# A change to a kernel

A Trainium2 kernel in Tile for eight cores. Each change is traced through the code before it is run; then its result is given, and at the end why.

## The inputs

From the reference program:

~~~python
kernel_name = 'mk_seq_postln_d1_jaxref_r8_0f6d5a'
~~~

The reference program's inputs, by name, type and shape, before any split over the cores:

~~~text
L0_attn_x: bfloat16 [2, 1024, 512]
L0_attn_Wq: bfloat16 [512, 512]
L0_attn_Wk: bfloat16 [512, 128]
L0_attn_Wv: bfloat16 [512, 128]
L0_attn_Wo: bfloat16 [512, 512]
L0_ffn_gate_w: bfloat16 [16, 512]
L0_ffn_w_gate_up: bfloat16 [16, 256, 512]
L0_ffn_w_down: bfloat16 [16, 512, 128]
L0_ffn_shared_w_gate_up: bfloat16 [1024, 512]
L0_ffn_shared_w_down: bfloat16 [512, 512]
~~~

## The kernel

This version passes the check below.

~~~python
import numpy as np
import ml_dtypes
from contextlib import ExitStack
import concourse.bass as bass
from concourse import mybir
AX = mybir.AxisListType.X
BF = mybir.dt.bfloat16
F16 = mybir.dt.float16
F32 = mybir.dt.float32
E = mybir.EngineType
ACTF = mybir.ActivationFunctionType
ALU = mybir.AluOpType
PSUM = bass.MemoryType.PSUM
ALL = ("core_a", "core_b", "hbm")
GROUPS = [list(range(8))]
S = 1024
D = 512
EPS = 1e-5
QK_SCALE = 0.125
EXP_SCALE = 0.25 / QK_SCALE**2
MAX_SCORE = 80.0
def input_shard_spec():
    return {
        "L0_attn_x": ("core_a", None, None),
        "L0_ffn_w_gate_up": (ALL, None, None),
        "L0_ffn_w_down": (ALL, None, None),
        "L0_ffn_shared_w_gate_up": (ALL, None),
        "L0_ffn_shared_w_down": (ALL, None),
    }
def _tables():
    inv = 1.0 / 10000.0 ** (np.arange(0, 16, 2, dtype=np.float64) / 16)
    ang = np.arange(S, dtype=np.float64)[None, :] * inv[:, None]
    cos, sin = np.cos(ang), np.sin(ang)
    tab = np.zeros((32, S), np.float64)
    for d in range(16):
        tab[d] = cos[d // 2]
        tab[16 + d] = sin[d // 2] * (1.0 if d % 2 == 0 else -1.0)
    tab = (np.tile(tab, (4, 1)) * QK_SCALE).astype(np.float16)
    p = np.arange(128)[:, None]
    i = np.arange(32)[None, :]
    per = []
    for c in range(4):
        mask = np.where(p <= 4 * i + c, 0.0, -1e30).astype(ml_dtypes.bfloat16).view(np.float16)
        per.append(np.concatenate([tab[:, 256 * c : 256 * c + 256], tab[:, c::4], mask], 1))
    ident = np.eye(128)
    perm = np.zeros((128, 128))
    for j in range(4):
        for d in range(16):
            perm[32 * j + d, 32 * j + d] = 1
            perm[32 * j + 16 + (d ^ 1), 32 * j + d] = 1
            perm[32 * j + (d ^ 1), 32 * j + 16 + d] = 1
            perm[32 * j + 16 + d, 32 * j + 16 + d] = 1
    groups = np.repeat(np.eye(4), 32, 0)
    cst = np.concatenate([ident, perm, groups], 1).astype(ml_dtypes.bfloat16)
    return np.ascontiguousarray(np.stack(per)), cst
def kernel(tc, ins, outs):
    nc = tc.nc
    x, Wq, Wk, Wv, Wo = (ins["L0_attn_" + n] for n in ("x", "Wq", "Wk", "Wv", "Wo"))
    gate_w, wgu, wd, sgu, sd = (
        ins["L0_ffn_" + n] for n in ("gate_w", "w_gate_up", "w_down", "shared_w_gate_up", "shared_w_down")
    )
    out = outs[0]
    per, cst = _tables()
    per_d = nc.inline_tensor(per, name="per_c")
    cst_d = nc.inline_tensor(cst, name="cst_c")
    pid = nc.partition_id()
    c = pid % 4
    ab = pid // 4
    with ExitStack() as st:
        const = st.enter_context(tc.tile_pool(name="const", bufs=1))
        att = st.enter_context(tc.tile_pool(name="att", bufs=1))
        early = st.enter_context(tc.tile_pool(name="early", bufs=1))
        first_cm = tc.tile_pool(name="first", bufs=1, reuse_waits="tile")
        first = first_cm.__enter__()
        misc = st.enter_context(tc.tile_pool(name="misc", bufs=2, space=PSUM))
        ybank = st.enter_context(tc.tile_pool(name="ybank", bufs=1, space=PSUM))
        start_cm = tc.tile_pool(name="start", bufs=5, space=PSUM, reuse_waits="tile")
        startp = start_cm.__enter__()
        st.enter_context(tc.manual_schedule(engines={E.PE, E.Pool, E.DVE, E.Activation}))
        def mt(shape, dt=F32):
            return misc.tile(shape, dt, tag="m", name="m")
        def ps_tile(shape, dt=F32):
            return startp.tile(shape, dt, tag="p", name="p")
        kg = [const.tile([128, 8, 256], F16, name=f"kg{G}") for G in range(2)]
        vg = const.tile([128, 8, 256], F16, name="vg")
        gs = const.tile([128, 8, 768], BF, name="gs")
        ge = [const.tile([128, 8, 1536], BF, name=f"ge{e}") for e in range(2)]
        every = [const.tile([128, 8, D], BF, name="ev0")] + [
            const.tile([128, 8, D // 2], BF, name=f"ev{h}") for h in (1, 2)
        ]
        shared = [kg[0], vg, kg[1], gs, *ge, *every]
        cc = st.enter_context(
            tc.collective(replica_groups=GROUPS, shared_outs=[t[:] for t in shared], sems=9)
        )
        def allgather(n, src):
            dst = shared[n]
            inc = cc.remote_dma_broadcast_einops(
                dst[:], src, remote_sem=cc.sems[n], repeat="R p f -> S p R f"
            )
            cc.wait_inc(cc.sems[n], inc, acquire=[dst[:]])
        cs = const.tile([128, 260], BF, name="cs")
        nc.scalar.dma_start(out=cs[:], in_=cst_d[:, :])
        ident, perm, groups = cs[:, 0:128], cs[:, 128:256], cs[:, 256:260]
        wk = first.tile([128, 4, 128], BF, name="wk")
        xk = first.tile([128, 2, D], BF, name="xk")
        nc.sync.dma_start(
            out=xk[:], in_=x[0, :, :].rearrange("(c b p) h -> c p b h", c=4, p=128)[bass.ds(c, 1)].squeeze(0)
        )
        nc.sync.dma_start(out=wk[:], in_=Wk[:, :].rearrange("(k p) n -> p k n", p=128))
        wv = first.tile([128, 4, 128], BF, name="wv")
        nc.sync.dma_start(out=wv[:], in_=Wv[:, :].rearrange("(k p) n -> p k n", p=128))
        pc = const.tile([128, 544], F16, name="pc")
        nc.sync.dma_start(out=pc[:], in_=per_d[:, :, :][bass.ds(c, 1)].squeeze(0))
        tk, tq, mk = pc[:, 0:256], pc[:, 256:512], pc[:, 512:544].bitcast(BF)
        wq = [first.tile([128, 4, 256], BF, name=f"wq{G}") for G in range(2)]
        def load_wq(G):
            nc.sync.dma_start(
                out=wq[G][:], in_=Wq[:, 256 * G : 256 * G + 256].rearrange("(k p) n -> p k n", p=128)
            )
        load_wq(0)
        xo = const.tile([128, 2, D], BF, name="xo")
        nc.sync.dma_start(
            out=xo[:], in_=x[0, :, :].rearrange("(t p c) h -> c p t h", c=4, p=128)[bass.ds(c, 1)].squeeze(0)
        )
        load_wq(1)
        sgu_n = early.tile([128, D], BF, name="sgu_n")
        nc.sync.dma_start(out=sgu_n[:], in_=sgu[:, :])
        sd_n = early.tile([64, D], BF, name="sd_n")
        nc.sync.dma_start(out=sd_n[:], in_=sd[:, :])
        zz = const.tile([128, 512], BF, name="zz")
        nc.vector.memset(zz[:], 0.0)
        pw = const.tile([128, 1], F32, name="pw")
        nc.gpsimd.memset(pw[:], -0.5)
        vaug = const.tile([128, 8, 8, 32], F16, name="vaug")
        nc.gpsimd.memset(vaug[:, :, :, 16:17], 1.0)
        KT = [att.tile([128, 4, S], F16, name=f"KT{G}") for G in range(2)]
        QT = [att.tile([128, 4, 256], F16, name=f"QT{G}") for G in range(2)]
        ptz = {off: att.tile([128, 16, 128], BF, name=f"ptz{off}") for off in (32, 64, 96)}
        for G, eng in ((0, nc.vector), (1, nc.gpsimd)):
            eng.memset(KT[G][:].rearrange("p j k -> p (j k)").bitcast(F32), 0.0)
        for off in ptz:
            nc.gpsimd.memset(ptz[off][:, :, 0:off], 0.0)
        def spin(n, alloc=ps_tile, w=256):
            ps = alloc([128, 512])
            for _ in range(n):
                nc.tensor.matmul(ps[:, 0:w], zz[:, 0:128], zz[:, 0:w], start=True, stop=True)
        spin(8, w=512)
        wkd = first.tile([128, 32, 2, 16], BF, name="wkd")
        wqd = first.tile([128, 32, 2, 16, 4], BF, name="wqd")
        wkd_v = wkd[:].rearrange("p (k G j) s d -> p k G (j s d)", k=4, G=2)
        wqd_v = wqd[:].rearrange("p (k G j) s d e -> p k G e (j s d)", k=4, G=2)
        for s_, eng in ((0, nc.vector.tensor_copy), (1, nc.scalar.copy)):
            eng(wkd[:, :, s_, :], wk[:].rearrange("p k (g d) -> p (k g) d", d=16))
        wqd_g = wqd[:].rearrange("p (k G j) s d e -> p G s k j d e", k=4, G=2)
        wq_g = [w[:].rearrange("p k (j e d) -> p k j d e", j=4, e=4) for w in wq]
        def dup_q(eng, G, s_, ks=range(4)):
            for k in ks:
                eng(wqd_g[:, G, s_, k], wq_g[G][:, k])
        def xposes(dst, src, engs):
            for b, eng in enumerate(engs):
                ps = ps_tile([128, 4, 128], BF)
                for k in range(4):
                    nc.tensor.transpose(ps[:, k, :], src[:, b, 128 * k : 128 * k + 128], ident)
                eng(dst[:, :, 128 * b : 128 * b + 128], ps[:])
        xkT = first.tile([128, 4, 256], BF, name="xkT")
        xposes(xkT, xk, [nc.vector.tensor_copy] * 2)
        spin(3)
        kab = first.tile([128, 2, 256], F16, name="kab")
        km = [first.tile([128, 256], F16, name=f"km{G}") for G in range(2)]
        vm = first.tile([128, 256], F16, name="vm")
        dup_q(nc.scalar.copy, 0, 1)
        def own_keys(G):
            ps = ps_tile([128, 256])
            for k in range(4):
                nc.tensor.matmul(ps[:], wkd_v[:, k, G], xkT[:, k, :], start=k == 0, stop=k == 3)
            nc.vector.tensor_mul(kab[:, G], ps[:], tk)
        def pair(G, eng):
            ps = ps_tile([128, 256])
            nc.tensor.matmul(ps[:], perm, kab[:, G], start=True, stop=True)
            eng(km[G][:], ps[:])
        own_keys(0)
        spin(4)
        dup_q(nc.vector.tensor_copy, 0, 0, (0,))
        pair(0, nc.vector.tensor_copy)
        own_keys(1)
        dup_q(nc.vector.tensor_copy, 0, 0, (1, 2, 3))
        xoT = first.tile([128, 4, 256], BF, name="xoT")
        xposes(xoT, xo, (nc.vector.tensor_copy, nc.scalar.copy))
        psv = ps_tile([128, 2, 128])
        for b in range(2):
            for k in range(4):
                nc.tensor.matmul(
                    psv[:, b, :], xkT[:, k, 128 * b : 128 * b + 128], wv[:, k, :], start=k == 0, stop=k == 3
                )
        nc.scalar.copy(vm[:], psv[:].rearrange("p b n -> p (b n)"))
        pair(1, nc.scalar.copy)
        allgather(0, km[0][:])
        allgather(1, vm[:])
        allgather(2, km[1][:])
        gu_n = early.tile([128, 4, D], BF, name="gu_n")
        nc.scalar.dma_start(out=gu_n[:], in_=wgu[:, :, :].rearrange("e (b p) h -> p (e b) h", p=128))
        wd_n = early.tile([128, 8, 128], BF, name="wd_n")
        nc.scalar.dma_start(out=wd_n[:], in_=wd[:, :, :].rearrange("e (b p) i -> p (e b) i", p=128))
        gw_n = early.tile([16, D], BF, name="gw_n")
        nc.scalar.dma_start(out=gw_n[:], in_=gate_w[:, :])
        wo = const.tile([128, 4, D], BF, name="wo")
        nc.scalar.dma_start(out=wo[:], in_=Wo[:, :].rearrange("(k p) n -> p k n", p=128))
        def keys(G, eng, js):
            src = kg[G][:].rearrange("p (a r) f -> p a r f", a=2)
            for j in js:
                rows = slice(32 * j, 32 * j + 32)
                eng(
                    KT[G][rows, j, :].rearrange("p (r t) -> p r t", r=4),
                    src[rows, bass.ds(ab, 1)].squeeze(1),
                )
        def queries(G, alloc):
            w = 1 if G == 0 else 2
            for e in range(4):
                if e % w == 0:
                    ps = alloc([128, w, 256])
                for k in range(4):
                    nc.tensor.matmul(ps[:, e % w, :], wqd_v[:, k, G, e], xoT[:, k, :], start=k == 0, stop=k == 3)
                if e % w == 0 and w == 2:
                    yield
                    continue
                nc.vector.tensor_mul(
                    QT[G][:, e + 1 - w : e + 1, :], ps[:], tq.unsqueeze(1).to_broadcast([128, w, 256])
                )
                yield
        q0 = queries(0, ps_tile)
        next(q0)
        next(q0)
        keys(0, nc.vector.tensor_copy, (0, 1))
        keys(0, nc.gpsimd.tensor_copy, (3,))
        keys(0, nc.scalar.copy, (2,))
        dup_q(nc.scalar.copy, 1, 1)
        for _ in q0:
            pass
        dup_q(nc.vector.tensor_copy, 1, 0)
        vgb = vg[:].rearrange("p (a r) f -> p a r f", a=2)[:, bass.ds(ab, 1)].squeeze(1)
        vgb = vgb.rearrange("p r (b g d) -> p (r b) g d", b=2, g=8)
        nc.vector.tensor_copy(vaug[:, :, :, 0:16], vgb)
        idf = const.tile([128, 128], F32, name="idf")
        nc.gpsimd.tensor_copy(idf[:], ident)
        ident16 = const.tile([128, 128], F16, name="ident16")
        nc.gpsimd.tensor_copy(ident16[:], ident)
        me = [early.tile([128, 1536], BF, name=f"me{e}") for e in range(2)]
        gT = const.tile([128, 4, 16], F32, name="gT")
        def expert_chunks():
            ms = early.tile([128, 768], BF, name="ms")
            ps = mt([128, 768], BF)
            for k in range(4):
                nc.tensor.transpose(ps[:, 128 * k : 128 * k + 128], sgu_n[:, 128 * k : 128 * k + 128], ident)
            for s in range(4):
                nc.tensor.transpose(
                    ps[:, 512 + 64 * s : 576 + 64 * s], sd_n[:, 128 * s : 128 * s + 128], ident[0:64, 0:64]
                )
            nc.vector.tensor_copy(ms[:], ps[:])
            allgather(3, ms[:])
            yield
            for e in range(2):
                ps = mt([128, 4, 2, 128], BF)
                for k in range(4):
                    for b in range(2):
                        nc.tensor.transpose(ps[:, k, b, :], gu_n[:, 2 * e + b, 128 * k : 128 * k + 128], ident)
                    if k == 1:
                        yield
                nc.vector.tensor_copy(me[e][:, 0:1024], ps[:].rearrange("p k b i -> p (k b i)"))
                yield
                ps = mt([128, 512], BF)
                for b in range(4):
                    nc.tensor.transpose(ps[:, 128 * b : 128 * b + 128], wd_n[:, 4 * e + b, :], ident)
                nc.vector.tensor_copy(me[e][:, 1024:1536], ps[:])
                allgather(4 + e, me[e][:])
                yield
            ps = mt([128, 4, 16], BF)
            for k in range(4):
                nc.tensor.transpose(ps[:, k, :], gw_n[:, 128 * k : 128 * k + 128], ident[0:16, 0:16])
            nc.vector.tensor_copy(gT[:], ps[:])
            yield
        sgu_g = gs[:, :, 0:512].rearrange("p r (k i) -> p r k i", k=4)
        sd_g = gs[:, :, 512:768].rearrange("p r (s h) -> p s r h", s=4)
        gu_g = [g[:, :, 0:1024].rearrange("p r (k i) -> p r k i", k=4) for g in ge]
        wd_g = [g[:, :, 1024:1536] for g in ge]
        start_cm.__exit__(None, None, None)
        def units(half):
            if half == 0:
                return [(half, G, kbs) for G in range(2) for kbs in ((0,), (1,), (2, 3))]
            return [(half, G, kbs) for G in range(2) for kbs in ((0,), (1,), (2,), (3,), (4,), (5,), (6, 7))]
        on = [att.tile([128, 2, 16, 16], F16, name=f"on{h}") for h in range(2)]
        class Attn:
            def __init__(self, spool, pvpool):
                self.spool, self.pvpool = spool, pvpool
                self.pts = {}
            @staticmethod
            def geom(u):
                half, G, kbs = u
                pos = 0
                for kb in kbs:
                    off = max(0, 32 * kb - 128 * half)
                    yield kb, off, 128 - off, 32 * kb >= 128 * half, pos
                    pos += 4 * (128 - off)
            def scores(self, u, jp):
                half, G, kbs = u
                sp = self.spool.tile([128, 2, 512], F32, name="sp")
                def cols(a, pos, n):
                    return sp[:, a, pos : pos + 4 * n].rearrange("p (e n) -> p e n", e=4)
                blocks = list(self.geom(u))
                for a in range(2):
                    todo = [(kb, off, n, diag, pos, m) for m in (0, 1) for kb, off, n, diag, pos in blocks if diag or not m]
                    for x_, (kb, off, n, diag, pos, m) in enumerate(todo):
                        flags = dict(start=x_ == 0, stop=x_ == len(todo) - 1)
                        if m:
                            nc.tensor.matmul(
                                cols(a, pos, n)[:, :, 0:32], ident, mk.unsqueeze(1).to_broadcast([128, 4, 32]), **flags
                            )
                        else:
                            nc.tensor.matmul(
                                cols(a, pos, n),
                                KT[G][:, 2 * jp + a, 128 * kb : 128 * kb + 128],
                                QT[G][:, :, 128 * half + off : 128 * half + 128],
                                **flags,
                            )
                for kb, off, n, diag, pos in self.geom(u):
                    w = pos + 4 * n
                    if jp == 0:
                        self.pts[u, kb] = ptz[off] if off else att.tile([128, 16, 128], BF, name="pt", tag="pt", bufs=3)
                    nc.scalar.activation(
                        self.pts[u, kb][:, 8 * jp : 8 * jp + 8, off:128].rearrange("p (a e) n -> p a e n", a=2),
                        sp[:, :, pos:w].rearrange("p a (e n) -> p a e n", e=4),
                        ACTF.Exp,
                        scale=EXP_SCALE,
                    )
            def values(self, u):
                half, G, kbs = u
                if kbs[0] == 0:
                    self.pv = self.pvpool.tile([128, 16, 32], F32, name="pv")
                last = kbs[-1] == (3 if half == 0 else 7)
                for kb, off, n, diag, pos in self.geom(u):
                    pt = self.pts[u, kb]
                    for j in range(4):
                        for e in range(4):
                            nc.tensor.matmul(
                                self.pv[:, 4 * j + e, 0:17],
                                pt[:, 4 * j + e, :],
                                vaug[:, kb, 4 * G + j, 0:17],
                                start=kb == 0 and j == 0 and e == 0,
                                stop=last and kb == kbs[-1] and j == 3 and e == 3,
                            )
                if last:
                    rs = att.tile([128, 16], F32, name="rs", bufs=2)
                    nc.vector.reciprocal(rs[:], self.pv[:, :, 16])
                    nc.vector.tensor_mul(
                        on[half][:, G], self.pv[:, :, 0:16], rs[:].unsqueeze(2).to_broadcast([128, 16, 16])
                    )
        def layernorm(dst, src, lo=0, hi=None):
            stt = work.tile([128, 6], F32, name="stt")
            nc.vector.bn_stats(stt[:], src)
            mv = work.tile([128, 2], F32, name="mv")
            nc.vector.bn_aggr(mv[:], stt[:])
            rstd = work.tile([128, 1], F32, name="rstd")
            nc.gpsimd.tensor_scalar_add(rstd[:], mv[:, 1:2], EPS)
            nc.gpsimd.tensor_tensor(rstd[:], rstd[:], pw[:], ALU.pow)
            def apply():
                for d, s in zip(dst, [src] if len(dst) == 1 else [src[:, 0:256], src[:, 256:512]]):
                    nc.vector.tensor_scalar(d, s, mv[:, 0:1], rstd[:], ALU.subtract, ALU.mult)
            return apply
        class Post:
            def __init__(self, half, alloc):
                self.half, self.alloc = half, alloc
            def flip(self):
                of = on[self.half][:].rearrange("p G h d -> p (G h d)")
                ps = self.alloc([128, 4, 128], F16)
                idh = ident16[:]
                for k in range(4):
                    nc.tensor.transpose(ps[:, k, :], of[:, 128 * k : 128 * k + 128], idh)
                oT = work.tile([128, 4, 128], F16, name="oT")
                (nc.scalar.copy if self.half else nc.vector.tensor_copy)(oT[:], ps[:])
                self.oT = oT
            def proj(self):
                ps = self.alloc([128, 512], F32)
                for k in range(4):
                    nc.tensor.matmul(ps[:], self.oT[:, k, :], wo[:, k, :], start=k == 0, stop=k == 3)
                r = work.tile([128, 512], F32, name="r", tag="r")
                nc.vector.tensor_add(r[:], ps[:], xo[:, self.half, :])
                self.x1 = work.tile([128, 512], F32, name="x1")
                self.ln = layernorm([self.x1[:]], r[:])
            def xT(self):
                ps = self.alloc([128, 4, 128], F32)
                for k in range(4):
                    nc.tensor.transpose(ps[:, k, :], self.x1[:, 128 * k : 128 * k + 128], idf[:])
                self.x1T = work.tile([128, 4, 128], F16, name="x1T")
                x1Tf = self.x1Tf = work.tile([128, 4, 128], F32, name="x1Tf", bufs=1)
                if self.half:
                    nc.scalar.copy(self.x1T[:], ps[:])
                    nc.vector.tensor_copy(x1Tf[:], ps[:])
                else:
                    nc.vector.tensor_copy(x1Tf[:], ps[:])
                    nc.vector.tensor_copy(self.x1T[:], x1Tf[:])
            def route(self):
                lg = self.alloc([128, 16], F32)
                for k in range(4):
                    nc.tensor.matmul(lg[:], self.x1Tf[:, k, :], gT[:, k, :], start=k == 0, stop=k == 3)
                l = work.tile([128, 16], F32, name="l")
                nc.vector.tensor_copy(l[:], lg[:])
                m8 = work.tile([128, 8], F32, name="m8")
                nc.vector.max(m8[:], l[:])
                nm = work.tile([128, 1], F32, name="nm")
                nc.vector.tensor_scalar_mul(nm[:], m8[:, 0:1], -1.0)
                p = work.tile([128, 16], F32, name="p")
                nc.scalar.activation(p[:], l[:], ACTF.Exp, bias=nm[:])
                self.rt = l, m8, p
            def route2(self):
                l, m8, p = self.rt
                pm = work.tile([128, 16], F32, name="pm")
                den = work.tile([128, 1], F32, name="den")
                nc.vector.scalar_tensor_tensor(
                    pm[:], l[:], m8[:, 1:2], p[:], ALU.is_ge, ALU.mult, accum_out=den[:]
                )
                rd = work.tile([128, 1], F32, name="rd")
                nc.vector.reciprocal(rd[:], den[:])
                self.cb = work.tile([128, 16], BF, name="cb")
                nc.vector.tensor_scalar(self.cb[:], pm[:], rd[:], 0.5, ALU.mult, ALU.mult)
            def cT(self):
                ps = self.alloc([16, 128], BF)
                nc.tensor.transpose(ps[:], self.cb[:], ident)
                self.cbT = work.tile([16, 128], BF, name="cbT")
                nc.vector.tensor_copy(self.cbT[:], ps[:])
                self.cw = work.tile([128, 2, 8, 128], BF, name="cw")
            def cwb(self, q):
                ps = self.alloc([128, 4, 128], F32)
                for i in range(4):
                    e = 2 * (4 * (q % 2) + i) + q // 2
                    nc.tensor.matmul(ps[:, i, :], ident[0:16, e : e + 1].to_broadcast([16, 128]), self.cbT[:], start=True, stop=True)
                (nc.scalar.copy if self.half else nc.vector.tensor_copy)(self.cw[:, q // 2, 4 * (q % 2) : 4 * (q % 2) + 4, :], ps[:])
        class Ffn:
            def __init__(self, post, gpool, ypool):
                self.post, self.gpool, self.ypool = post, gpool, ypool
                self.gu = []
                self.deep = False
            def gate_up(self, batch, which, q):
                if q == 0:
                    self.gu = self.gu[:which] + [self.gpool()]
                dst = self.gu[which]
                for k in range(4):
                    if batch == 0:
                        lw = sgu_g[:, 4 * which + q, k, :]
                    else:
                        lw = gu_g[(batch - 1) // 2][:, 4 * ((batch - 1) % 2) + q, k, 128 * which : 128 * which + 128]
                    nc.tensor.matmul(
                        dst[:, 128 * q : 128 * q + 128], lw, self.post.x1T[:, k, :], start=k == 0, stop=k == 3
                    )
                if which == 1 and q == 1:
                    self.s2 = work.tile([128, 512], BF, name="s2")
                    nc.vector.scalar_tensor_tensor(self.s2[:], self.th[:], 1.0, self.gu[0], ALU.add, ALU.mult)
                    if batch:
                        b = batch - 1
                        cwv = self.post.cw[:, b // 2, 4 * (b % 2) : 4 * (b % 2) + 4, :]
                        s3 = work.tile([128, 512], BF, name="s3")
                        nc.vector.tensor_mul(s3[:], self.s2[:], cwv.rearrange("p e t -> p (e t)"))
                        self.s2 = s3
                if q < 3:
                    return
                if which == 0:
                    th = work.tile([128, 512], BF, name="th")
                    nc.scalar.activation(th[:], dst, ACTF.Tanh, scale=0.5)
                    self.th = th
                    return
                a = work.tile([128, 4, 128], BF, name="a")
                af = a[:].rearrange("p e t -> p (e t)")
                if batch == 0:
                    nc.vector.scalar_tensor_tensor(af, self.s2[:], 0.5, dst, ALU.mult, ALU.mult)
                else:
                    for h in (0, 1) if batch == 4 and self.post.half else (slice(0, 512),):
                        h = slice(256 * h, 256 * h + 256) if isinstance(h, int) else h
                        nc.vector.tensor_mul(af[:, h], self.s2[:, h], dst[:, h])
                self.a = a
            def down(self, batch, q, a):
                if batch == 0:
                    if q == 0:
                        self.y = self.ypool()
                    rhs = sd_g[:, q]
                else:
                    b = batch - 1
                    rhs = wd_g[b // 2][:, 4 * (b % 2) + q, :]
                nc.tensor.matmul(
                    self.y, a[:, q, :], rhs, start=batch == 0 and q == 0, stop=batch == 4 and q == 3
                )
            def chunks(self):
                prev = None
                for batch in range(6):
                    g = [("g", batch, 0, q) for q in range(4)] if batch < 5 else []
                    u = [("g", batch, 1, q) for q in range(4)] if batch < 5 else []
                    pa = prev
                    dn = [("d", batch - 1, q, pa) for q in range(4)] if pa is not None else []
                    ch = g + u + dn if self.deep else g + dn + u
                    for i, t in enumerate(ch):
                        if t[0] == "g":
                            self.gate_up(*t[1:])
                        else:
                            self.down(*t[1:])
                        yield
                    prev = self.a
            def finish(self, pieces):
                r2 = work.tile([128, 512], F32, name="r2", tag="r")
                nc.vector.tensor_add(r2[:], self.y, self.post.x1[:])
                fin = work.tile([128, 512], BF, name="fin")
                w = 512 // len(pieces)
                parts = [fin[:, w * i : w * i + w] for i in range(len(pieces))]
                layernorm(parts, r2[:])()
                half = self.post.half
                for i, (n, part) in enumerate(zip(pieces, parts)):
                    allgather(n, part)
                for i, n in enumerate(pieces):
                    for b in range(2):
                        nc.sync.dma_start(
                            out=out[b, 512 * half : 512 * half + 512, w * i : w * i + w].rearrange(
                                "(p c) h -> p c h", c=4
                            ),
                            in_=shared[n][:, 4 * b : 4 * b + 4, :],
                        )
        def take(gen, n):
            for _ in range(n):
                if next(gen, "end") == "end":
                    return False
            return True
        def yalloc(shape, dt=F32):
            return ybank.tile(shape, dt, tag="y", name="y")
        post = [Post(0, mt), Post(1, None)]
        def ytile():
            return ybank.tile([128, 512], F32, tag="y", name="y")[:]
        fA = Ffn(post[0], lambda: mt([128, 512])[:], ytile)
        pa = post[0]
        def ffn_a():
            pa.alloc = yalloc
            fA.deep = True
            yield from fA.chunks()
        seq = units(0) + units(1)
        n_a = len(units(0))
        ex = expert_chunks()
        fill = ffn_a()
        sq = [att.tile([128, 2, S], BF, name=f"sq{G}") for G in range(2)]
        flag = att.tile([1, 1], mybir.dt.int32, name="flag")
        mwide = att.tile([128, 224], BF, name="mwide")
        def squares(G):
            q = QT[G][:].rearrange("p e q -> p (e q)")
            nc.vector.tensor_mul(sq[G][:, 0], q, q)
            k = kg[G][:].rearrange("p (a r) f -> p a r f", a=2)[:, bass.ds(ab, 1)].squeeze(1)
            nc.vector.tensor_mul(sq[G][:, 1].rearrange("p (r t) -> p r t", r=4), k, k)
        def norms():
            ps = mt([128, 2, 16, 4])
            for i in range(32):
                X, G, ch = i // 16, i // 8 % 2, i % 8
                nc.tensor.matmul(
                    ps[:, X, i % 16, :], sq[G][:, X, 128 * ch : 128 * ch + 128], groups, start=i == 0, stop=i == 31
                )
            mx = att.tile([128, 2], F32, name="mx")
            nc.vector.reduce_max(mx[:], ps[:].rearrange("p x c j -> p x (c j)"), axis=AX)
            return mx
        def bound(mx):
            ps = mt([1, 2, 128])
            for X in range(2):
                nc.tensor.matmul(ps[:, X, :], mx[:, X : X + 1], idf[:], start=X == 0, stop=X == 1)
            m2 = att.tile([1, 2], F32, name="m2")
            nc.vector.reduce_max(m2[:], ps[:], axis=AX)
            pr = att.tile([1, 1], F32, name="pr")
            nc.vector.tensor_mul(pr[:], m2[:, 0:1], m2[:, 1:2])
            nc.vector.tensor_single_scalar(flag[:], pr[:], (MAX_SCORE / EXP_SCALE) ** 2, ALU.is_le)
        step = tc.alloc_semaphore("step")
        xs = att.tile([128, 6], F32, name="xs")
        def exact_attention(half, alloc):
            nkb = 4 if half == 0 else 8
            banks = [alloc([128, 512]), alloc([128, 512])]
            pt = sq[0][:].rearrange("p x (k q) -> p (x k) q", q=128).bitcast(F16)
            ptT = sq[1][:].rearrange("p x (k q) -> p (x k) q", q=128).bitcast(F16)
            pn = pt.rearrange("p k q -> p (k q)")
            nb = nkb // 4
            V, A, P = nc.vector, nc.scalar, nc.tensor
            per_head = 6 + 4 * nb
            heads = [(G, h) for G in range(2) for h in range(16)]
            def at_step(eng, n, *insts):
                eng.wait_ge(step, n)
                for i in insts:
                    last = i()
                last.then_inc(step, 1)
            def scores(G, e, j):
                for g in range(nb):
                    diag = [kb for kb in range(4 * g, 4 * g + 4) if 32 * kb >= 128 * half]
                    last = P.matmul(
                        banks[g][:],
                        QT[G][:, bass.ds(e, 1), 128 * half : 128 * half + 128].squeeze(1),
                        KT[G][:, bass.ds(j, 1), 512 * g : 512 * g + 512].squeeze(1),
                        start=True,
                        stop=not diag,
                    )
                    for kb in diag:
                        off = 32 * kb - 128 * half
                        last = P.matmul(
                            banks[g][:, 128 * (kb % 4) : 128 * (kb % 4) + 128],
                            mwide[:, 96 - off : 224 - off],
                            ident,
                            start=False,
                            stop=kb == diag[-1],
                        )
                return last
            def turned(g):
                return banks[g][:, 0:256].bitcast(F16).rearrange("p (b q) -> p b q", b=4)
            def flips(g):
                for b in range(4):
                    last = P.transpose(turned(g)[:, b, :], pt[:, 4 * g + b, :], ident16[:])
                return last
            def mix(G, j):
                for kb in range(nkb):
                    last = P.matmul(
                        banks[0][:, 0:17],
                        ptT[:, kb, :],
                        vaug[:, kb, bass.ds(4 * G + j, 1), 0:17].squeeze(1),
                        start=kb == 0,
                        stop=kb == nkb - 1,
                    )
                return last
            with tc.tile_critical(name=f"exact{half}", sync_engine=E.DVE):
                at_step(V, 0, lambda: V.memset(mwide[:, 0:96], -1e30))
                at_step(V, 1, lambda: V.tensor_copy(mwide[:, 96:128], mk))
                at_step(V, 2, lambda: V.memset(mwide[:, 128:224], 0.0))
                at_step(V, 3, lambda: V.memset(xs[:], -1e30))
                for n, (G, h) in enumerate(heads):
                    t = 5 + per_head * n
                    for g in range(nb):
                        at_step(V, t + g, lambda: V.reduce_max(xs[:, g : g + 1], banks[g][:], axis=AX))
                    t += nb
                    at_step(V, t, lambda: V.tensor_max(xs[:, 2:3], xs[:, 0:1], xs[:, 1:2]))
                    at_step(V, t + 1, lambda: V.tensor_scalar_mul(xs[:, 3:4], xs[:, 2:3], -EXP_SCALE))
                    t += 2
                    for g in range(nb):
                        at_step(
                            A,
                            t + g,
                            lambda: A.activation(
                                pn[:, 512 * g : 512 * g + 512],
                                banks[g][:],
                                ACTF.Exp,
                                scale=EXP_SCALE,
                                bias=xs[:, 3:4],
                            ),
                        )
                    t += nb
                    for g in range(nb):
                        at_step(V, t + 2 * g + 1, lambda: V.tensor_copy(ptT[:, 4 * g : 4 * g + 4, :], turned(g)))
                    t += 2 * nb + 1
                    at_step(V, t, lambda: V.reciprocal(xs[:, 4:5], banks[0][:, 16:17]))
                    at_step(
                        V,
                        t + 1,
                        lambda: V.tensor_scalar_mul(on[half][:, G, h, :], banks[0][:, 0:16], xs[:, 4:5]),
                    )
                V.wait_ge(step, 4 + per_head * len(heads))
                V.sem_clear(step)
                for G in range(2):
                    with nc.Fori(0, 16, engines=[E.PE]) as h:
                        t = 4 + per_head * (h + 16 * G)
                        at_step(P, t, lambda: scores(G, h % 4, h // 4))
                        for g in range(nb):
                            at_step(P, t + 3 + 2 * nb + 2 * g, lambda: flips(g))
                        at_step(P, t + 3 + 4 * nb, lambda: mix(G, h // 4))
        with tc.tile_pool(name="spool", bufs=2, space=PSUM, reuse_waits="tile") as spool, tc.tile_pool(
            name="pvpool", bufs=1, space=PSUM, reuse_waits="tile"
        ) as pvpool:
            at = Attn(spool, pvpool)
            at.scores(seq[0], 0)
            at.scores(seq[0], 1)
            q1 = queries(1, mt)
            take(q1, 2)
            at.scores(seq[1], 0)
            keys(1, nc.gpsimd.tensor_copy, range(4))
            side = [pa.route, pa.route2, pa.cT] + [lambda q=q: pa.cwb(q) for q in range(4)]
            for i, u in enumerate(seq):
                if i + 1 < len(seq):
                    at.scores(seq[i + 1], 1)
                at.values(u)
                if i + 2 < len(seq):
                    at.scores(seq[i + 2], 0)
                if i == 0:
                    take(q1, 3)
                    first_cm.__exit__(None, None, None)
                    work = st.enter_context(tc.tile_pool(name="work", bufs=2, reuse_waits="tile"))
                    squares(0)
                elif i <= 5:
                    take(ex, (1, 2, 1, 0, 1)[i - 1])
                    if i == 1:
                        squares(1)
                    elif i == 3:
                        mx = norms()
                    elif i == 4:
                        bound(mx)
                    elif i == 5:
                        safe = nc.values_load(flag[:], engines=[E.PE, E.Activation, E.DVE], min_val=0, max_val=1)
                elif i == 6:
                    take(ex, 1)
                    with tc.If(safe == 0):
                        exact_attention(0, mt)
                    pa.flip()
                elif i == 7:
                    take(ex, 1)
                    pa.proj()
                elif i == 8:
                    take(ex, 2)
                elif i == 9:
                    pa.ln()
                    pa.xT()
                else:
                    if i > 10 and side:
                        side.pop(0)()
                    take(fill, 2)
        with tc.tile_pool(name="xpool", bufs=5, space=PSUM, reuse_waits="tile") as xpool:
            def xt(shape, dt=F32):
                return xpool.tile(shape, dt, tag="x", name="x")
            p = post[1]
            p.alloc = xt
            fA.gpool, fA.deep = (lambda: xt([128, 512])[:]), True
            fB = Ffn(p, fA.gpool, ytile)
            fB.deep = True
            gB = fB.chunks()
            with tc.If(safe == 0):
                exact_attention(1, xt)
            def rest():
                while take(fill, 1):
                    yield
                for _ in range(8):
                    take(gB, 1)
                    yield
            r = rest()
            for f, n in (
                (p.flip, 3),
                (p.proj, 9),
                (lambda: p.ln(), 4),
                (p.xT, 5),
                (p.route, 6),
                (p.route2, 4),
                (p.cT, 3),
                (lambda: p.cwb(0), 2),
                (lambda: p.cwb(1), 2),
                (lambda: p.cwb(2), 2),
                (lambda: p.cwb(3), 0),
            ):
                f()
                take(r, n)
            while take(r, 1):
                pass
            fA.finish([6])
            for _ in gB:
                pass
            fB.finish([7, 8])
~~~

## The check

Each version is built for the chip and then run in the instruction-level simulator with its race detector on. The run must end, and the outputs must be finite and agree with the reference within bounds. A version can fail by a data race, a semaphore race, a deadlock, NaN or inf, wrong values, a read of memory that it has not written, or a refusal by the build. The simulator fills memory that was never written with NaN and refuses most reads of bytes that still belong to an earlier tile. Tile gives a tile its slot at its first write; tiles of one tag take their slots in the order in which the code first writes them, while other ready work may be reordered; a deadlock over slots is found when the kernel is built. The race detector takes semaphore waits and drains, with what follows from them, as order. Queue order serves between TensorE's matmuls and transposes, except in the row-tile case below; on another engine it does not order a compute instruction's write after an earlier compute instruction's read, whatever the distance. It also counts as data races, when nothing orders them, two engines on one PSUM bank and 32-partition quadrant, reads included; two matmuls from different row tiles of one tiling mode into one bank and quadrant; and two Pool instructions in which different Q7 cores both read or both write the same 16 partitions, the cores being counted from each operand's start partition. A wait on an engine's compute instruction covers its earlier compute instructions. Most reads of SBUF or PSUM bytes last written under another tensor's name are refused, padding included.

## Change 1, to the kernel above

~~~diff
--- before.py
+++ after.py
@@ -292,6 +292,7 @@
             def __init__(self, spool, pvpool):
                 self.spool, self.pvpool = spool, pvpool
                 self.pts = {}
+                self.tiled = ()
             @staticmethod
             def geom(u):
                 half, G, kbs = u
@@ -307,6 +308,7 @@
                     return sp[:, a, pos : pos + 4 * n].rearrange("p (e n) -> p e n", e=4)
                 blocks = list(self.geom(u))
                 for a in range(2):
+                    rows = slice(64 * jp + 32 * a, 64 * jp + 32 * a + 32) if u in self.tiled else slice(0, 128)
                     todo = [(kb, off, n, diag, pos, m) for m in (0, 1) for kb, off, n, diag, pos in blocks if diag or not m]
                     for x_, (kb, off, n, diag, pos, m) in enumerate(todo):
                         flags = dict(start=x_ == 0, stop=x_ == len(todo) - 1)
@@ -317,8 +319,8 @@
                         else:
                             nc.tensor.matmul(
                                 cols(a, pos, n),
-                                KT[G][:, 2 * jp + a, 128 * kb : 128 * kb + 128],
-                                QT[G][:, :, 128 * half + off : 128 * half + 128],
+                                KT[G][rows, 2 * jp + a, 128 * kb : 128 * kb + 128],
+                                QT[G][rows, :, 128 * half + off : 128 * half + 128],
                                 **flags,
                             )
                 for kb, off, n, diag, pos in self.geom(u):
@@ -667,6 +669,7 @@
             name="pvpool", bufs=1, space=PSUM, reuse_waits="tile"
         ) as pvpool:
             at = Attn(spool, pvpool)
+            at.tiled = seq[11:]
             at.scores(seq[0], 0)
             at.scores(seq[0], 1)
             q1 = queries(1, mt)
@@ -709,9 +712,10 @@
                     pa.ln()
                     pa.xT()
                 else:
-                    if i > 10 and side:
-                        side.pop(0)()
-                    take(fill, 2)
+                    for _ in range(1 + (i % 2)):
+                        if i > 10 and side:
+                            side.pop(0)()
+                    take(fill, 4)
         with tc.tile_pool(name="xpool", bufs=5, space=PSUM, reuse_waits="tile") as xpool:
             def xt(shape, dt=F32):
                 return xpool.tile(shape, dt, tag="x", name="x")
~~~

### Trace

Step 1, the hunks in order.
- `self.tiled = ()`: a Python attribute on `Attn`, touching no buffer.
- `rows = ...` in `scores`: picks a 32-row band for units in `self.tiled`, otherwise all 128 rows.
- The score matmul: both operands, `KT[G]` and `QT[G]`, are sliced by `rows`. The output `cols(a, pos, n)` in `sp` (PSUM, tag `sp`, bufs 2) is unchanged.
- `at.tiled = seq[11:]`: selects the units.
- The `else` branch for i >= 10: `side` is popped once or twice per trip, and `take(fill, 4)` replaces `take(fill, 2)`. This moves uses of `misc` (tag `m`), of `ybank` (tag `y`, bufs 1) and of `work` tiles.

Step 2, are the banded scores the same sums? `seq` has 6 + 14 = 20 units, so `seq[11:]` is (1,0,(5,)), (1,0,(6,7)) and the seven units of G = 1 in half 1. For j = 2*jp + a the band is 64*jp + 32*a = 32*j. `keys` writes `KT[G][rows, j, :]` only for rows 32*j to 32*j+31, and the memset `eng.memset(KT[G]...)` zeroes the rest. The dropped 96 rows contribute zero times finite `QT`. The values are therefore equal, apart from rounding order.

Step 3, are the operands legal? Both start at partition 0, 32, 64 or 96 and have 32 rows, so the row tile agrees between stationary and moving operand. The stationary operand has 128 columns, so the output covers all four quadrants from partition 0. `start` on the first matmul clears the bank in all four quadrants, and the later mask matmuls accumulate there. The Trainium skill's PSUM page defines the zero region as the whole bank times the quadrants written, which fits.

Step 4, do different row tiles meet in one bank? `sp` is [128, 2, 512] fp32, so `a` selects a bank. Calls to `scores` alternate jp: (0,0), (0,1), (1,0), (1,1), and so on, with two slots. jp = 0 therefore always takes one slot and jp = 1 the other. Each bank sees one row tile, j = 2*jp + a. The next tile in a slot follows the release that waits for the `activation` reading it. Within a bank, the mask matmul with `ident` uses all 128 rows, which is another tiling mode, while the check names row tiles of one mode. The kernel already mixes 128-row `sgu_n` and 64-row `sd_n` transposes in one bank in `expert_chunks`. For (6,7), the two score matmuls share a row tile, then two masks follow. No conflict arises here.

Step 5, the pacing. `take(fill, 4)` stands at the level of the `for`, so it runs once per trip. The chunks of `fA` come with `fA.deep = True`, so `ch = g + u + dn`. Batch 0 has no `dn`: chunks 1 to 8. Batch 1 has g at 9–12, u at 13–16, and dn at 17–20. Chunk 17 is `down(0, 0)`, which runs `self.y = self.ypool()` and writes the tile of tag `y` by matmul.

By trip:
- i = 10: no pop (`i > 10` is false); chunks 1–4. The first `next` also sets `pa.alloc = yalloc`.
- i = 11: two pops, `route` and `route2`; chunks 5–8.
- i = 12: one pop, `cT`; chunks 9–12.
- i = 13: two pops, `cwb(0)` and `cwb(1)`; chunks 13–16.
- i = 14: one pop, `cwb(2)`; chunks 17–20.
- i = 15: `cwb(3)`; the second pass finds `side` empty; chunks 21–24.

Step 6, does batch 1 read `cw` after it is written? `gate_up(1, 1, 1)` is chunk 14 and reads `cw[:, 0, 0:4]`. `cwb(0)` writes it earlier in trip 13. Batch 2's read is chunk 26 or later and needs `cwb(1)`, also earlier. This place closes in program order.

Step 7, can `cwb(3)` get a bank after chunk 17? `cwb` does `ps = self.alloc([128, 4, 128], F32)`, and `self.alloc` is `yalloc`, that is `ybank.tile(shape, dt, tag="y", name="y")`, with `bufs=1`. `ytile` uses the same pool and tag. Tag `y` is first written in code order: `cwb(2)`, then `fA.y` at chunk 17 in trip 14, then the `cwb(3)` tile in trip 15.

The slot of `fA.y` is released only after all its accessors. The last is `nc.vector.tensor_add(r2[:], self.y, self.post.x1[:])` in `fA.finish([6])`, after `stop=batch == 4 and q == 3`. So the matmuls of `cwb(3)` wait for that add.

The add waits for the down matmuls of batch 4. Those use `a`, made from `s3`, which reads `cwv = self.post.cw[:, b // 2, 4 * (b % 2) : ...]` with b = 3, that is `cw[:, 1, 4:8]`. Only `cwb(3)` writes those bytes, by copying from the very tile that has no slot. The wait is circular. TensorE's order under `manual_schedule` adds the same cycle a second time, since the later `down` matmuls stand behind `cwb(3)`.

Step 8, was this cycle there before? With two chunks and one pop per trip, `cwb(3)` came at i = 17, when chunks through 14 had been issued; chunk 17 fell at i = 18. All seven side steps finished before `fA.y` took the slot. The new pace moves chunk 17 forward to trip 14 and `cwb(3)` only to trip 15, so the order is reversed by exactly one step.

Step 9, the remaining place: tag `m` with two slots. From i = 10 only `fA.gpool` draws on it, with two tiles per batch, each consumed by `th`, `s2` and `a`. The faster pace keeps that order, so nothing else blocks there.

Step 10, weighing. The row-tiled scores hold: right rows, one row tile per bank. The pacing hunk makes a slot cycle on `ybank` that no schedule can avoid, because it follows from code order and from data. It should be found when the kernel is built, before any value or race can be judged. The forecast is a deadlock over the single `y` slot.

Verdict before the run: it deadlocks (chance of passing: 3 in 100).

### Result

The version deadlocked.

~~~text
concourse.bass_interp.DeadlockException: Deadlock detected!
Tile y_1702 (needed by I-1703, InstMatmult from kernel.py::436) is waiting for a slot of tag 'y' (without tag= or offset=, a tile's tag is its name) of pool 'ybank' (bufs=1); all of that tag's slots are held by y_1670.
If the tiles on a line above must be live at the same time, raise bufs= for their tag or give some of them another tag.
Core 0, ins I-1704, InstMatmult from kernel.py::436 deadlocked waiting for instruction I-1703, InstMatmult from kernel.py::436 to start in instruction I-1704
Core 0, ins I-1705, InstMatmult from kernel.py::436 deadlocked waiting for instruction I-1704, InstMatmult from kernel.py::436 to start in instruction I-1705
Core 0, ins I-1707, InstTensorCopy from kernel.py::437 deadlocked waiting for instruction I-1704, InstMatmult from kernel.py::436 to complete in instruction I-1707
Core 0, ins I-1707, InstTensorCopy from kernel.py::437 deadlocked waiting for instruction I-1706, InstMatmult from kernel.py::436 to complete in instruction I-1707
Core 0, ins I-1707, InstTensorCopy from kernel.py::437 deadlocked waiting for instruction I-1705, InstMatmult 
~~~

## Trying a fix

Step 7 found this: y_1702, first written by I-1703, is likely the tile of `cwb(3)`, and y_1670 likely `fA.y`, holding the only slot of `ybank`. The seventh side step must precede chunk 17 in trip 14; two pops per trip supply that and keep `take(fill, 4)`.

~~~diff
--- before.py
+++ after.py
@@ -713,5 +713,5 @@
                     pa.xT()
                 else:
-                    for _ in range(1 + (i % 2)):
+                    for _ in range(2):
                         if i > 10 and side:
                             side.pop(0)()
~~~

Trips 11 to 13 pop six side steps and trip 14 pops `cwb(3)` before chunk 17 takes `y`. Forty of 60 chunks then leave 20 for `rest`, so `gB` starts at pull 21, the last one after `p.xT`, where `x1T` exists; its eight chunks never touch `y`. PSUM stays at eight banks. The remaining risk is a race the deadlock hid, around 32-row scores and 128-row masks in one bank; their tiling modes differ, so passing is likely. Chance of passing: 86 in 100.

The patched version passed the check.

The run confirms that the order of the side steps alone lifts the deadlock, and that the row bands and `take(fill, 4)` pass with it; it was not run on a chip. The patch cures the fault: `cwb(3)` now really precedes chunk 17, with no wait or slot added. It gives up only the change's alternation of one and two pops. The failing build's message bears out what the try marks as likely: line 436 is the matmul of `cwb` and line 437 its copy, so y_1702 is a tile of `cwb`. Every other tile of tag `y` in this loop is read and done with inside its own step, so the holder is `fA.y`, and in code order only `cwb(3)` comes after it.

## Why change 1 failed

The check's statement gives the deciding rule: tiles of one tag are first written in code order. With `bufs=1`, a short tile that the long-lived tile's last reader depends on must therefore come before that long-lived tile. Before the change the slower pace protected these lines: `cwb(3)` stood at i = 17, and `down(0, 0)` came only at i = 18.

On a chip. The build stops while the instructions are being ordered, so no program exists and nothing reaches a chip.

The trace in hindsight. Step 7 decided it, with step 5's count beneath it, and both hold. Recounting step 8 agrees: with two chunks a trip, 14 chunks had been issued before `cwb(3)` at i = 17. Step 4's "jp = 0 therefore always takes one slot" rests on the builder's slot choice, which is not printed. The failing build tested no score values; the patched version keeps the row bands unchanged, so the check finds no fault in them there. It also keeps `take(fill, 4)`, so step 9's claim about tag `m` was run at that pace, and nothing blocked.

To carry over. When a change alters how two interleaved streams of steps are paced, and both draw on a tag with `bufs=1`, recount the trip in which the long-lived tile takes the slot, and check that every short tile that its later writers and readers depend on is issued earlier.
